# A change to a kernel

A Trainium2 kernel in Tile for eight cores. Each change is traced through the code before it is run; then its result is given, and at the end why.

## The inputs

From the reference program:

~~~python
kernel_name = 'mk_xattn_ffn_d1_seqx_r8_e2d1ea'
~~~

The reference program's inputs, by name, type and shape, before any split over the cores:

~~~text
x: bfloat16 [4, 256, 128]
ctx_768: bfloat16 [4, 1601, 96]
L0_xattn_Wq: bfloat16 [128, 512]
L0_xattn_Wk: bfloat16 [96, 512]
L0_xattn_Wv: bfloat16 [96, 512]
L0_xattn_Wo: bfloat16 [512, 128]
L0_xattn_bo: bfloat16 [128]
L0_ffn_router_w: bfloat16 [128, 8]
L0_ffn_router_b: bfloat16 [8]
L0_ffn_sw1: bfloat16 [128, 256]
L0_ffn_sb1: bfloat16 [256]
L0_ffn_sw2: bfloat16 [256, 128]
L0_ffn_sb2: bfloat16 [128]
L0_ffn_rw1: bfloat16 [8, 128, 256]
L0_ffn_rb1: bfloat16 [8, 256]
L0_ffn_rw2: bfloat16 [8, 256, 128]
L0_ffn_rb2: bfloat16 [8, 128]
~~~

## The kernel

This version passes the check below.

~~~python
from concourse import mybir
import concourse.bass as bass
from concourse.libnrt import PhysicalAddress, get_dma_mask_from_physical, logical_to_physical_core_id
ACT = mybir.ActivationFunctionType
ALU = mybir.AluOpType
BF = mybir.dt.bfloat16
F32 = mybir.dt.float32
U32 = mybir.dt.uint32
I32 = mybir.dt.int32
AX = mybir.AxisListType
def input_shard_spec():
    b = ("core_a", "core_b")
    return {"x": (b, "hbm", None), "ctx_768": (b, None, None)}
def kernel(tc, ins, outs):
    nc = tc.nc
    out = outs[0][:, :, :]
    ins = {k: v[tuple(slice(None) for _ in v.shape)] for k, v in ins.items()}
    x_d = ins["x"][0]
    c_d = ins["ctx_768"][0]
    KL = 65
    SAFE = 230400.0
    with (
        tc.sbuf_pool(name="w", bufs=1) as wp,
        tc.sbuf_pool(name="es", bufs=3) as ep,
        tc.psum_pool(name="big", bufs=2) as big,
        tc.psum_pool(name="opa", bufs=1) as opa,
        tc.psum_pool(name="opb", bufs=1) as opb,
        tc.psum_pool(name="yp", bufs=1) as yp,
        tc.psum_pool(name="mp", bufs=1) as mp,
    ):
        mine = wp.tile([128, 128], BF, name="mine")
        every = nc.dram_tensor("every_rows", [1024, 128], BF)[:, :]
        def sb(name, shape, dt=BF):
            return wp.tile(shape, dt, name=name)
        with tc.collective(replica_groups=[list(range(8))], shared_outs=[every], sems=1) as cc, tc.manual_schedule():
            (recv,) = cc.sems
            V, A, T, P, S = nc.vector, nc.scalar, nc.tensor, nc.gpsimd, nc.sync
            A.preload_act_table_set("natural_log_exp_and_others")
            x_sb = sb("x_sb", [128, 128])
            ctx = sb("ctx", [128, 12, 96])
            ctxl = sb("ctxl", [KL, 96])
            wq = sb("wq", [128, 512])
            wk = sb("wk", [96, 512])
            wv = sb("wv", [96, 512])
            bob = sb("bob", [128, 128])
            rw = sb("rw", [128, 8])
            rb = sb("rb", [128, 8])
            w1 = sb("w1", [128, 9, 256])
            w2 = sb("w2", [128, 9, 256])
            b1 = sb("b1", [128, 256])
            b2 = sb("b2", [128, 128])
            rb2 = sb("rb2", [128, 128])
            cv = c_d[0:1536].rearrange("(p t) c -> p t c", t=12)
            warm = sb("warm", [128, 512])
            V.memset(warm[:], 0.0)
            wkz = sb("wkz", [128, 2, 4, 96])
            woz = sb("woz", [128, 2, 4, 128])
            V.memset(woz[64:128, 0], 0.0)
            V.memset(woz[0:64, 1], 0.0)
            for t_ in (b1, b2, rb2, rb):
                V.memset(t_[:], 0.0)
            S.dma_start(out=x_sb[:], in_=x_d)
            S.dma_start(out=wk[:], in_=ins["L0_xattn_Wk"])
            S.dma_start(out=wq[:], in_=ins["L0_xattn_Wq"])
            S.dma_start(out=ctx[:, 0:4, :], in_=cv[:, 0:4, :])
            S.dma_start(out=wv[:], in_=ins["L0_xattn_Wv"])
            S.dma_start(out=ctx[:, 4:12, :], in_=cv[:, 4:12, :])
            S.dma_start(out=ctxl[:], in_=c_d[1536:1601])
            wo_d = ins["L0_xattn_Wo"].rearrange("(j a p) d -> p a j d", a=2, p=64)
            S.dma_start(out=woz[0:64, 0], in_=wo_d[:, 0])
            S.dma_start(out=woz[64:128, 1], in_=wo_d[:, 1])
            S.dma_start(out=bob[:], in_=ins["L0_xattn_bo"].unsqueeze(0).to_broadcast([128, 128]))
            S.dma_start(out=rw[:], in_=ins["L0_ffn_router_w"])
            S.dma_start(out=rb[0:1, :], in_=ins["L0_ffn_router_b"].unsqueeze(0))
            S.dma_start(out=b1[0:1, :], in_=ins["L0_ffn_sb1"].unsqueeze(0))
            S.dma_start(out=b1[1:9, :], in_=ins["L0_ffn_rb1"])
            S.dma_start(out=b2[0:1, :], in_=ins["L0_xattn_bo"].unsqueeze(0))
            S.dma_start(out=b2[1:2, :], in_=ins["L0_ffn_sb2"].unsqueeze(0))
            S.dma_start(out=rb2[0:8, :], in_=ins["L0_ffn_rb2"])
            S.dma_start(out=w1[:, 0, :], in_=ins["L0_ffn_sw1"])
            S.dma_start(out=w1[:, 1:9, :], in_=ins["L0_ffn_rw1"].rearrange("e d h -> d e h"))
            S.dma_start(out=w2[:, 0, :], in_=ins["L0_ffn_sw2"].rearrange("(p k) d -> p (k d)", k=2))
            S.dma_start(out=w2[:, 1:9, :], in_=ins["L0_ffn_rw2"].rearrange("e (p k) d -> p e (k d)", k=2))
            eps = sb("eps", [128, 1], F32)
            V.memset(eps[:], 1e-5)
            ones = sb("ones", [128, 128])
            V.memset(ones[:], 1.0)
            onesd = sb("onesd", [128, 128])
            V.memset(onesd[:], 1.0 / 128)
            V.memset(wkz[64:128, 0], 0.0)
            V.memset(wkz[0:64, 1], 0.0)
            ident = sb("ident", [128, 128])
            P.memset(ident[:], 0.0)
            P.affine_select(out=ident[:], in_=ident[:], compare_op=ALU.not_equal, fill=1.0,
                            base=0, pattern=[[-1, 128]], channel_multiplier=1)
            ctx1 = sb("ctx1", [128, 13, 97])
            P.memset(ctx1[:, :, 96:97], 1.0)
            iota = sb("iota", [128, 8], F32)
            P.iota(iota[:], pattern=[[1, 8]], base=0, channel_multiplier=0, allow_small_or_imprecise_dtypes=True)
            P.tensor_copy(out=ctx1[:, 0:4, 0:96], in_=ctx[:, 0:4, :])
            P.tensor_copy(out=ctx1[:, 4:12, 0:96], in_=ctx[:, 4:12, :])
            P.tensor_copy(out=ctx1[0:KL, 12, 0:96], in_=ctxl[:])
            rw32 = sb("rw32", [128, 8], F32)
            rbh = sb("rbh", [128, 8])
            xb = sb("xb", [128, 128], F32)
            P.tensor_tensor(out=xb[:], in0=x_sb[:], in1=bob[:], op=ALU.add)
            def dummy(tile, n, w=512):
                for _ in range(n):
                    T.matmul(tile[:, 0, 0:w], lhsT=warm[:, 0:128], rhs=warm[:, 0:w], start=True, stop=True)
            st = sb("st", [128, 6], F32)
            mv = sb("mv", [128, 2], F32)
            rs = sb("rs", [128, 2], F32)
            xn = sb("xn", [128, 128])
            V.bn_stats(out=st[:], in_=x_sb[:])
            V.bn_aggr(out=mv[:], in_=st[:])
            A.activation(out=rs[:, 0:1], in_=mv[:, 1:2], func=ACT.Ln, bias=eps[:])
            A.activation(out=rs[:, 1:2], in_=rs[:, 0:1], func=ACT.Exp, scale=-0.5)
            V.tensor_scalar(out=xn[:], in0=x_sb[:], scalar1=mv[:, 0:1], scalar2=rs[:, 1:2],
                            op0=ALU.subtract, op1=ALU.mult)
            wm = big.tile([128, 2, 512], F32, tag="s", name="wm")
            dummy(wm, 5)
            wvT = sb("wvT", [128, 4, 96])
            xnT = sb("xnT", [128, 128])
            qT = sb("qT", [128, 4, 128])
            ctxT = sb("ctxT", [96, 13, 128])
            qp = sb("qp", [96, 2, 512])
            wk_ps = yp.tile([128, 4, 96], BF, tag="y", name="wk_ps")
            for j in range(4):
                T.transpose(wk_ps[:, j, :], wk[:, j * 128:(j + 1) * 128], ident[0:96, 0:96])
            A.copy(out=wkz[0:64, 0], in_=wk_ps[0:64])
            A.copy(out=wkz[64:128, 1], in_=wk_ps[64:128])
            dummy(wm, 1, 512)
            xn_ps = mp.tile([128, 128], BF, tag="m", name="xn_ps")
            T.transpose(xn_ps[:], xn[:], ident[:])
            V.tensor_copy(out=xnT[:], in_=xn_ps[:])
            wv_ps = opa.tile([128, 4, 96], BF, tag="o", name="wv_ps")
            for j in range(4):
                T.transpose(wv_ps[:, j, :], wv[:, j * 128:(j + 1) * 128], ident[0:96, 0:96])
            q0 = mp.tile([128, 128], F32, tag="m", name="q0")
            q1 = yp.tile([128, 128], F32, tag="y", name="q1")
            q23 = opb.tile([128, 2, 128], F32, tag="o", name="q23")
            T.matmul(q0[:], lhsT=wq[:, 0:128], rhs=xnT[:], start=True, stop=True)
            T.matmul(q1[:], lhsT=wq[:, 128:256], rhs=xnT[:], start=True, stop=True)
            for j in range(2):
                T.matmul(q23[:, j, :], lhsT=wq[:, (2 + j) * 128:(3 + j) * 128], rhs=xnT[:], start=(j == 0), stop=(j == 1))
            V.tensor_copy(out=qT[:, 0, :], in_=q0[:])
            V.tensor_copy(out=wvT[:], in_=wv_ps[:])
            A.copy(out=qT[:, 1, :], in_=q1[:])
            A.copy(out=qT[:, 2:4, :], in_=q23[:])
            c_ps = big.tile([96, 2, 128], BF, tag="s", name="c_ps")
            for t in range(2):
                T.transpose(c_ps[:, t, :], ctx[:, t, :], ident[:])
            V.tensor_copy(out=ctxT[:, 0:2, :], in_=c_ps[:])
            c_ps1 = big.tile([96, 3, 128], BF, tag="s", name="c_ps1")
            def qprime(g, pools):
                res = []
                for par, (pool, tag) in enumerate(pools):
                    ps = pool.tile([96, 2, 128], F32, tag=tag, name=f"qp_ps{g}{par}")
                    for k in range(2):
                        T.matmul(ps[:, k, :], lhsT=wkz[:, par, 2 * g + k, :], rhs=qT[:, 2 * g + k, :], start=(k == 0), stop=(k == 1))
                    res.append(ps)
                return res
            ps = qprime(0, ((mp, "m"), (yp, "y")))
            V.tensor_copy(out=qp[:, 0, 0:256], in_=ps[0][:].rearrange("p a b -> p (a b)"))
            A.copy(out=qp[:, 0, 256:512], in_=ps[1][:].rearrange("p a b -> p (a b)"))
            for t in range(2, 5):
                T.transpose(c_ps1[:, t - 2, :], ctx[:, t, :], ident[:])
            V.tensor_copy(out=ctxT[:, 2:5, :], in_=c_ps1[:])
            q1 = qprime(1, ((opb, "o"), (opa, "o")))
            A.copy(out=qp[:, 1, 0:256], in_=q1[0][:].rearrange("p a b -> p (a b)"))
            V.tensor_copy(out=qp[:, 1, 256:512], in_=q1[1][:].rearrange("p a b -> p (a b)"))
            def ctx_rest():
                c_ps2 = opb.tile([96, 8, 128], BF, tag="o", name="c_ps2")
                for t in range(5, 12):
                    T.transpose(c_ps2[:, t - 5, :], ctx[:, t, :], ident[:])
                T.transpose(c_ps2[:, 7, 0:KL], ctxl[:], ident[0:KL, 0:KL])
                V.tensor_copy(out=ctxT[:, 5:8, :], in_=c_ps2[:, 0:3, :])
                V.tensor_copy(out=ctxT[:, 8:12, :], in_=c_ps2[:, 3:7, :])
                V.tensor_copy(out=ctxT[:, 12, 0:KL], in_=c_ps2[:, 7, 0:KL])
            steps = [(0, (0,))] + [(0, (t, t + 1)) for t in range(1, 12, 2)]
            steps += [(1, (t, t + 1)) for t in range(0, 12, 2)] + [(1, (12,))]
            rows = lambda t: 128 if t < 12 else KL
            s_t = {}
            o_t = {}
            def qk(i):
                g, ts = steps[i]
                s = big.tile([128, 2, 512], F32, tag="s", name=f"s{i}")
                for a, t in enumerate(ts):
                    w = 256 if i == 0 else 512
                    for c in range(0, 512, w):
                        T.matmul(s[0:rows(t), a, c:c + w], lhsT=ctxT[:, t, 0:rows(t)], rhs=qp[:, g, c:c + w], start=True, stop=True)
                s_t[i] = s
            def ex_(i):
                g, ts = steps[i]
                s = s_t[i]
                es = ep.tile([128, 2, 4, 128], BF, tag="es", name=f"es{i}")
                if len(ts) == 2 and ts[1] < 12:
                    A.activation(out=es[:].rearrange("p a h t -> p (a h t)"), in_=s[:].rearrange("p a b -> p (a b)"),
                                 func=ACT.Exp, scale=0.125)
                else:
                    for a, t in enumerate(ts):
                        m = rows(t)
                        A.activation(out=es[0:m, a].rearrange("p h t -> p (h t)"), in_=s[0:m, a, :], func=ACT.Exp, scale=0.125)
                s_t[i] = es
            def oslot(g, h):
                return (o_t[0][0], h) if g == 0 else (o_t[1][h // 2], h % 2)
            def av(i):
                g, ts = steps[i]
                es = s_t[i]
                per = 4 if g == 0 else 2
                for a, t in enumerate(ts):
                    m = rows(t)
                    for h in (0, 1, 2, 3) if i < 13 else (2, 3, 0, 1):
                        o_, k = oslot(g, h)
                        T.matmul(o_[:, k, :], lhsT=es[0:m, a, h, :], rhs=ctx1[0:m, t, :],
                                 start=(t == 0 and k == 0), stop=(t == 12 and k == per - 1))
            gm = sb("gm", [96, 8, 128])
            gmc = sb("gmc", [96, 8, 128])
            gsum = sb("gsum", [96, 8], F32)
            xbc = sb("xbc", [128, 128], F32)
            xhi = sb("xhi", [128, 128])
            xlo = sb("xlo", [128, 128])
            rden = sb("rden", [128, 8], F32)
            on = sb("on", [128, 8, 96])
            onT = sb("onT", [96, 8, 128])
            hold = {}
            sqc = sb("sqc", [128, 13, 96])
            sqq = sb("sqq", [96, 1024])
            sqm = sb("sqm", [96, 512])
            cn = sb("cn", [128, 13], F32)
            nrm = sb("nrm", [128, 2])
            nmx = sb("nmx", [1, 2], F32)
            flag = sb("flag", [1, 1], I32)
            qpf = qp[:].rearrange("p g c -> p (g c)")
            gps = []
            gsv = gsum[:].rearrange("p (g a k) -> p g a k", g=2, a=2)
            def side_gp(par):
                pool, tag = ((mp, "m"), (yp, "y"))[par]
                gp = pool.tile([96, 4, 128], F32, tag=tag, name=f"gp{par}")
                for k in range(4):
                    T.matmul(gp[:, k, :], lhsT=wvT[:, k, :], rhs=woz[:, par, k, :], start=(k == 0), stop=(k == 3))
                gps.append(gp[:].rearrange("p (g k) c -> p g k c", g=2))
                V.tensor_reduce(out=gsv[:, :, par, :], in_=gps[par], axis=AX.X, op=ALU.add)
            def side_gm():
                V.tensor_scalar(out=gsum[:], in0=gsum[:], scalar1=1.0 / 128, scalar2=None, op0=ALU.mult)
                for par in range(2):
                    for g in range(2):
                        gs = slice(4 * g + 2 * par, 4 * g + 2 * par + 2)
                        V.tensor_tensor(out=gmc[:, gs, :], in0=gps[par][:, g], in1=gsum[:, gs].unsqueeze(2).to_broadcast([96, 2, 128]), op=ALU.subtract)
                        P.tensor_tensor(out=gm[:, gs, :], in0=gmc[:, gs, :], in1=gsum[:, gs].unsqueeze(2).to_broadcast([96, 2, 128]), op=ALU.add)
            def recip(o_, h0, n):
                V.reciprocal(out=rden[:, h0:h0 + n], in_=o_[:, :, 96])
            def norm_dve(o_, h0, n):
                V.tensor_tensor(out=on[:, h0:h0 + n, :], in0=o_[:, :, 0:96],
                                in1=rden[:, h0:h0 + n].unsqueeze(2).to_broadcast([128, n, 96]), op=ALU.mult)
            def side(i):
                if i == 0:
                    side_gp(0)
                    side_gp(1)
                    P.memset(cn[:], 0.0)
                    P.tensor_tensor(out=sqq[:], in0=qpf, in1=qpf, op=ALU.mult)
                    P.tensor_tensor(out=sqc[:, 0:12, :], in0=ctx[:], in1=ctx[:], op=ALU.mult)
                    P.tensor_tensor(out=sqc[0:KL, 12, :], in0=ctxl[:], in1=ctxl[:], op=ALU.mult)
                elif i == 3:
                    qn = opb.tile([128, 4], F32, tag="o", name="qn")
                    for j in range(4):
                        T.matmul(qn[:, j:j + 1], lhsT=sqm[:, j * 128:(j + 1) * 128], rhs=ones[0:96, 0:1], start=(j == 0), stop=(j == 3))
                    V.tensor_reduce(out=nrm[:, 0:1], in_=qn[:], axis=AX.X, op=ALU.max)
                elif i == 2:
                    V.tensor_tensor(out=sqm[:], in0=sqq[:, 0:512], in1=sqq[:, 512:1024], op=ALU.max)
                    side_gm()
                elif i == 5:
                    V.tensor_reduce(out=cn[:, 0:12], in_=sqc[:, 0:12, :], axis=AX.X, op=ALU.add)
                    V.tensor_reduce(out=cn[0:KL, 12:13], in_=sqc[0:KL, 12:13, :], axis=AX.X, op=ALU.add)
                    V.tensor_reduce(out=nrm[:, 1:2], in_=cn[:], axis=AX.X, op=ALU.max)
                elif i == 10:
                    nt = mp.tile([128, 2, 128], F32, tag="m", name="nt")
                    for j in range(2):
                        T.matmul(nt[:, j, :], lhsT=nrm[:, j:j + 1].to_broadcast([128, 128]), rhs=ident[:], start=(j == 0), stop=(j == 1))
                    V.tensor_reduce(out=nmx[:], in_=nt[0:1], axis=AX.X, op=ALU.max)
                    V.tensor_scalar(out=flag[:], in0=nmx[:, 0:1], scalar1=nmx[:, 1:2], scalar2=SAFE, op0=ALU.mult, op1=ALU.is_le)
                elif i == 6:
                    recip(o_t[0][0], 0, 4)
                    norm_dve(o_t[0][0], 0, 4)
                    V.tensor_scalar(out=rw32[:], in0=rw[:], scalar1=0.5, scalar2=None, op0=ALU.mult)
                    V.tensor_scalar(out=rbh[:], in0=rb[:], scalar1=0.5, scalar2=None, op0=ALU.mult)
                    st2 = sb("st2", [128, 6], F32)
                    mv2 = sb("mv2", [128, 2], F32)
                    V.bn_stats(out=st2[:], in_=xb[:])
                    V.bn_aggr(out=mv2[:], in_=st2[:])
                    V.tensor_scalar(out=xbc[:], in0=xb[:], scalar1=mv2[:, 0:1], scalar2=None, op0=ALU.subtract)
                    V.tensor_copy(out=xhi[:], in_=xbc[:])
                    V.tensor_tensor(out=xlo[:], in0=xbc[:], in1=xhi[:], op=ALU.subtract)
            qk(0)
            qk(1)
            ctx_rest()
            n = len(steps)
            for i in range(n):
                ex_(i)
                if i + 2 < n:
                    qk(i + 2)
                if i == 0:
                    o_t[0] = [opa.tile([128, 4, 97], F32, tag="o", name="o0")]
                if i == 7:
                    o_t[1] = [opb.tile([128, 2, 97], F32, tag="o", name="o1a"), yp.tile([128, 2, 97], F32, tag="y", name="o1b")]
                av(i)
                side(i)
            hq = []
            def hbias(n):
                for _ in range(n):
                    i = hold.setdefault("hb", 0)
                    hold["hb"] = i + 1
                    g, c, k = i // 4, i // 2 % 2, i % 2
                    if i % 4 == 0:
                        hq.append(big.tile([128, 2, 2, 256], F32, tag="s", name=f"hq{g}"))
                    e0 = 1 + 4 * g + 2 * c
                    T.matmul(hq[g][:, c, k, :], lhsT=b1[:, k::2], rhs=ident[:, e0:e0 + 2].unsqueeze(2).to_broadcast([128, 2, 128]), start=(k == 0), stop=False)
            safe = nc.values_load(flag[0:1, 0:1], min_val=0, max_val=1)
            ctxTf = ctxT[:].rearrange("p t k -> p (t k)")
            with tc.If(safe == 0):
                pf = sb("pf", [128, 13 * 128])
                pT = sb("pT", [128, 13, 128])
                mx = sb("mx", [128, 4], F32)
                ofb = sb("ofb", [128, 8, 97], F32)
                with tc.For_i(0, 8) as hi:
                    s1 = big.tile([128, 1024], F32, tag="s", name="fs1")
                    s2 = big.tile([128, 1024], F32, tag="s", name="fs2")
                    for dst, k0, n in ((s1[:, 0:512], 0, 512), (s1[:, 512:1024], 512, 512), (s2[:, 0:512], 1024, 512), (s2[:, 512:577], 1536, KL)):
                        T.matmul(dst, lhsT=qpf[:, bass.ds(hi * 128, 128)], rhs=ctxTf[:, k0:k0 + n], start=True, stop=True)
                    V.tensor_reduce(out=mx[:, 0:1], in_=s1[:], axis=AX.X, op=ALU.max)
                    V.tensor_reduce(out=mx[:, 1:2], in_=s2[:, 0:577], axis=AX.X, op=ALU.max)
                    V.tensor_tensor(out=mx[:, 2:3], in0=mx[:, 0:1], in1=mx[:, 1:2], op=ALU.max)
                    V.tensor_scalar(out=mx[:, 3:4], in0=mx[:, 2:3], scalar1=-0.125, scalar2=None, op0=ALU.mult)
                    A.activation(out=pf[:, 0:1024], in_=s1[:], func=ACT.Exp, scale=0.125, bias=mx[:, 3:4])
                    A.activation(out=pf[:, 1024:1601], in_=s2[:, 0:577], func=ACT.Exp, scale=0.125, bias=mx[:, 3:4])
                    tp = big.tile([128, 16, 128], BF, tag="s", name="ftp")
                    for t in range(13):
                        T.transpose(tp[0:rows(t), t, :], pf[:, t * 128:t * 128 + rows(t)], ident[:])
                    V.tensor_copy(out=pT[:, 0:12, :], in_=tp[:, 0:12, :])
                    V.tensor_copy(out=pT[0:KL, 12, :], in_=tp[0:KL, 12, :])
                    fo = mp.tile([128, 97], F32, tag="m", name="fo")
                    for t in range(13):
                        T.matmul(fo[:], lhsT=pT[0:rows(t), t, :], rhs=ctx1[0:rows(t), t, :], start=(t == 0), stop=(t == 12))
                    V.tensor_copy(out=ofb[:, bass.ds(hi, 1), :], in_=fo[:].unsqueeze(1))
                recip(ofb[:, 0:4, :], 0, 4)
                norm_dve(ofb[:, 0:4, :], 0, 4)
                V.tensor_copy(out=o_t[1][0][:], in_=ofb[:, 4:6, :])
                V.tensor_copy(out=o_t[1][1][:], in_=ofb[:, 6:8, :])
            recip(o_t[1][1], 6, 2)
            recip(o_t[1][0], 4, 2)
            for h in range(2):
                A.activation(out=on[:, 6 + h, :], in_=o_t[1][1][:, h, 0:96], func=ACT.Copy, scale=rden[:, 6 + h:7 + h])
            norm_dve(o_t[1][0], 4, 2)
            y = opa.tile([128, 128], F32, tag="o", name="y")
            t0 = [big.tile([96, 2, 128], BF, tag="s", name=f"t0{a}") for a in range(2)]
            for j in range(4):
                T.transpose(t0[j // 2][:, j % 2, :], on[:, j, :], ident[:])
            V.tensor_copy(out=onT[:, 0:2, :], in_=t0[0][:])
            A.copy(out=onT[:, 2:4, :], in_=t0[1][:])
            t1a = mp.tile([96, 2, 128], BF, tag="m", name="t1a")
            t1b = yp.tile([96, 2, 128], BF, tag="y", name="t1b")
            for j in range(2):
                T.transpose(t1a[:, j, :], on[:, 4 + j, :], ident[:])
            for j in range(2):
                T.transpose(t1b[:, j, :], on[:, 6 + j, :], ident[:])
            V.tensor_copy(out=onT[:, 4:6, :], in_=t1a[:])
            A.copy(out=onT[:, 6:8, :], in_=t1b[:])
            T.matmul(y[:], lhsT=xhi[:], rhs=ident[:], start=True, stop=False)
            T.matmul(y[:], lhsT=xlo[:], rhs=ident[:], start=False, stop=False)
            for j in range(4):
                T.matmul(y[:], lhsT=gmc[:, j, :], rhs=onT[:, j, :], start=False, stop=False)
            for j in range(4, 8):
                T.matmul(y[:], lhsT=gmc[:, j, :], rhs=onT[:, j, :], start=False, stop=(j == 7))
            fin = opb.tile([128, 1, 128], F32, tag="o", name="fin")
            T.matmul(fin[:, 0, :], lhsT=ident[:], rhs=x_sb[:], start=True, stop=False)
            for j in range(7):
                T.matmul(fin[:, 0, :], lhsT=onT[:, j, :], rhs=gm[:, j, :], start=False, stop=False)
            sq = sb("sq", [128, 128])
            A.activation(out=sq[:], in_=y[:], func=ACT.Square)
            var = mp.tile([128, 512], F32, tag="m", name="var")
            T.matmul(var[:, 0:128], lhsT=onesd[:], rhs=sq[:], start=True, stop=True)
            T.matmul(fin[:, 0, :], lhsT=onT[:, 7, :], rhs=gm[:, 7, :], start=False, stop=False)
            lnv = sb("lnv", [128, 128], F32)
            rsb = sb("rsb", [128, 128], F32)
            A.activation(out=lnv[:], in_=var[:, 0:128], func=ACT.Ln, bias=eps[:])
            A.activation(out=rsb[:], in_=lnv[:], func=ACT.Exp, scale=-0.5)
            A.preload_act_table_set("gelu_and_others")
            xmT = sb("xmT", [128, 128])
            xmT32 = sb("xmT32", [128, 128], F32)
            V.tensor_tensor(out=xmT32[:], in0=y[:], in1=rsb[:], op=ALU.mult)
            V.tensor_copy(out=xmT[:], in_=xmT32[:])
            hbias(8)
            hp = yp.tile([128, 2, 128], F32, tag="y", name="hp")
            for k in range(2):
                T.matmul(hp[:, k, :], lhsT=b1[:, k::2], rhs=ident[:, 0:1].to_broadcast([128, 128]), start=(k == 0), stop=False)
            T.matmul(fin[:, 0, :], lhsT=ones[:], rhs=b2[:], start=False, stop=False)
            lg = mp.tile([128, 512], F32, tag="m", name="lg")
            T.matmul(lg[:, 0:8], lhsT=ones[:], rhs=rbh[:], start=True, stop=False)
            T.matmul(lg[:, 0:8], lhsT=xmT32[:], rhs=rw32[:], start=False, stop=True)
            lgs = sb("lgs", [128, 8], F32)
            m8 = sb("m8", [128, 8], F32)
            mi = sb("mi", [128, 8], U32)
            mf = sb("mf", [128, 2], F32)
            mk = sb("mk", [128, 8], F32)
            th = sb("th", [128, 8], F32)
            de = sb("de", [128, 8], F32)
            exn = sb("exn", [128, 8], F32)
            su = sb("su", [128, 2], F32)
            wt = sb("wt", [128, 8], F32)
            V.tensor_copy(out=lgs[:], in_=lg[:, 0:8])
            V.max(out=m8[:], in_=lg[:, 0:8])
            A.activation(out=th[:], in_=lgs[:], func=ACT.Tanh, bias=m8[:, 0:1], scale=-1.0)
            V.max_index(out=mi[:], in_max=m8[:], in_values=lgs[:])
            V.tensor_copy(out=mf[:], in_=mi[:, 0:2])
            V.tensor_scalar(out=de[:], in0=th[:], scalar1=1.0, scalar2=None, op0=ALU.add)
            V.tensor_scalar(out=mk[:], in0=iota[:], scalar1=mf[:, 0:1], scalar2=None, op0=ALU.is_equal)
            V.reciprocal(out=de[:], in_=de[:])
            V.scalar_tensor_tensor(out=mk[:], in0=iota[:], scalar=mf[:, 1:2], in1=mk[:], op0=ALU.is_equal, op1=ALU.add)
            V.scalar_tensor_tensor(out=exn[:], in0=th[:], scalar=1.0, in1=de[:], op0=ALU.subtract, op1=ALU.mult,
                                   accum_out=su[:, 0:1])
            V.reciprocal(out=su[:, 1:2], in_=su[:, 0:1])
            V.scalar_tensor_tensor(out=wt[:], in0=exn[:], scalar=su[:, 1:2], in1=mk[:], op0=ALU.mult, op1=ALU.mult)
            he = sb("he", [128, 4, 2, 2, 128])
            hs = sb("hs", [128, 2, 128])
            prod = sb("prod", [128, 8, 128])
            s01 = sb("s01", [128, 128])
            def up(c):
                h_ = hq[c // 2]
                for e2 in range(2):
                    for k in range(2):
                        T.matmul(h_[:, c % 2, k, e2 * 128:(e2 + 1) * 128], lhsT=w1[:, 1 + 2 * c + e2, k::2], rhs=xmT[:],
                                 start=False, stop=(e2 == 1 and k == 1))
            o2 = {}
            def down(c):
                pool, tag = ((opa, "o"), (mp, "m"), (big, "s"), (big, "s"))[c]
                o2[c] = pool.tile([128, 2, 128], F32, tag=tag, name=f"o2{c}")
                o_ = o2[c]
                for e2 in range(2):
                    e = 2 * c + e2
                    T.matmul(o_[:, e2, :], lhsT=ident[:, e:e + 1].to_broadcast([128, 128]), rhs=rb2[:], start=(e2 == 0), stop=False)
                for e2 in range(2):
                    for k in range(2):
                        T.matmul(o_[:, e2, :], lhsT=he[:, c, k, e2, :], rhs=w2[:, 1 + 2 * c + e2, k * 128:(k + 1) * 128],
                                 start=False, stop=(e2 == 1 and k == 1))
            def comb(c):
                V.tensor_tensor(out=prod[:, 2 * c:2 * c + 2, :], in0=o2[c][:, :, :],
                                in1=wt[:, 2 * c:2 * c + 2].unsqueeze(2).to_broadcast([128, 2, 128]), op=ALU.mult)
            def acc(c):
                for e2 in range(2):
                    T.matmul(fin[:, 0, :], lhsT=ident[:], rhs=prod[:, 2 * c + e2, :], start=False, stop=False)
            def gelu(c):
                A.activation(out=he[:, c].rearrange("p k e t -> p (k e t)"), in_=hq[c // 2][:, c % 2].rearrange("p k x -> p (k x)"), func=ACT.Gelu)
            def half(e2, pool, tag):
                o_ = pool.tile([128, 128], F32, tag=tag, name=f"o23{e2}")
                e = 6 + e2
                T.matmul(o_[:], lhsT=ident[:, e:e + 1].to_broadcast([128, 128]), rhs=rb2[:], start=True, stop=False)
                for k in range(2):
                    T.matmul(o_[:], lhsT=he[:, 3, k, e2, :], rhs=w2[:, 7 + e2, k * 128:(k + 1) * 128], start=False, stop=(k == 1))
                return o_
            for c in range(4):
                up(c)
            for k in range(2):
                T.matmul(hp[:, k, :], lhsT=w1[:, 0, k::2], rhs=xmT[:], start=False, stop=(k == 1))
            for c in range(3):
                gelu(c)
            for e2 in range(2):
                A.activation(out=he[:, 3, :, e2, :], in_=hq[1][:, 1, :, e2 * 128:(e2 + 1) * 128], func=ACT.Gelu)
            A.activation(out=hs[:].rearrange("p k t -> p (k t)"), in_=hp[:].rearrange("p k t -> p (k t)"), func=ACT.Gelu)
            down(0)
            comb(0)
            P.tensor_tensor(out=s01[:], in0=prod[:, 0, :], in1=prod[:, 1, :], op=ALU.add)
            down(1)
            comb(1)
            down(2)
            comb(2)
            o6 = half(0, opa, "o")
            A.activation(out=prod[:, 6, :], in_=o6[:], func=ACT.Copy, scale=wt[:, 6:7])
            o7 = half(1, big, "s")
            pr7 = sb("pr7", [128, 128], F32)
            V.tensor_scalar(out=pr7[:], in0=o7[:], scalar1=wt[:, 7:8], scalar2=None, op0=ALU.mult)
            acc(1)
            T.matmul(fin[:, 0, :], lhsT=ident[:], rhs=s01[:], start=False, stop=False)
            for k in range(2):
                T.matmul(fin[:, 0, :], lhsT=hs[:, k, :], rhs=w2[:, 0, k * 128:(k + 1) * 128], start=False, stop=False)
            acc(2)
            T.matmul(fin[:, 0, :], lhsT=ident[:], rhs=prod[:, 6, :], start=False, stop=True)
            V.tensor_tensor(out=mine[:], in0=fin[:, 0, :], in1=pr7[:], op=ALU.add)
            for arm in tc.SwitchCoreId([mybir.EngineType.Pool, mybir.EngineType.SP], n=128):
                rank = arm.logical % 8
                first = arm.logical - rank
                cores = [logical_to_physical_core_id(first + k, arm.node_id_4) for k in range(8)]
                masks = [get_dma_mask_from_physical(c, cores[0]) for c in cores]
                to = PhysicalAddress.from_phys(cores[0], node_id=arm.node_id_4)
                cc.remote_dma(every[rank * 128:(rank + 1) * 128, :], mine[:], remote_sem=recv, pid=to.pnc,
                              routing_id=to.rid, dma_engine_mask=masks[rank])
                if rank == 0:
                    cc.wait_inc(recv, sum(m.bit_count() for m in masks), acquire=[every])
                    S.dma_start(out=out.rearrange("b t f -> (b t) f"), in_=every)
~~~

## The check

Each version is built for the chip and then run in the instruction-level simulator with its race detector on. The run must end, and the outputs must be finite and agree with the reference within bounds. A version can fail by a data race, a semaphore race, a deadlock, NaN or inf, wrong values, a read of memory that it has not written, or a refusal by the build. The simulator fills memory that was never written with NaN and refuses most reads of bytes that still belong to an earlier tile. Tile gives a tile its slot at its first write; tiles of one tag take their slots in the order in which the code first writes them, while other ready work may be reordered; a deadlock over slots is found when the kernel is built.

## Change 1, to the kernel above

~~~diff
--- before.py
+++ after.py
@@ -1,6 +1,5 @@
 from concourse import mybir
 import concourse.bass as bass
-from concourse.libnrt import PhysicalAddress, get_dma_mask_from_physical, logical_to_physical_core_id
 ACT = mybir.ActivationFunctionType
 ALU = mybir.AluOpType
 BF = mybir.dt.bfloat16
@@ -29,10 +28,10 @@
         tc.psum_pool(name="mp", bufs=1) as mp,
     ):
         mine = wp.tile([128, 128], BF, name="mine")
-        every = nc.dram_tensor("every_rows", [1024, 128], BF)[:, :]
+        every = wp.tile([128, 8, 128], BF, name="every")
         def sb(name, shape, dt=BF):
             return wp.tile(shape, dt, name=name)
-        with tc.collective(replica_groups=[list(range(8))], shared_outs=[every], sems=1) as cc, tc.manual_schedule():
+        with tc.collective(replica_groups=[list(range(8))], shared_outs=[every[:]], sems=1) as cc, tc.manual_schedule():
             (recv,) = cc.sems
             V, A, T, P, S = nc.vector, nc.scalar, nc.tensor, nc.gpsimd, nc.sync
             A.preload_act_table_set("natural_log_exp_and_others")
@@ -81,6 +80,8 @@
             S.dma_start(out=w1[:, 1:9, :], in_=ins["L0_ffn_rw1"].rearrange("e d h -> d e h"))
             S.dma_start(out=w2[:, 0, :], in_=ins["L0_ffn_sw2"].rearrange("(p k) d -> p (k d)", k=2))
             S.dma_start(out=w2[:, 1:9, :], in_=ins["L0_ffn_rw2"].rearrange("e (p k) d -> p e (k d)", k=2))
+            ctxT = sb("ctxT", [96, 13, 128])
+            V.memset(ctxT[:, 12, 64:128], 0.0)
             eps = sb("eps", [128, 1], F32)
             V.memset(eps[:], 1e-5)
             ones = sb("ones", [128, 128])
@@ -122,7 +123,6 @@
             wvT = sb("wvT", [128, 4, 96])
             xnT = sb("xnT", [128, 128])
             qT = sb("qT", [128, 4, 128])
-            ctxT = sb("ctxT", [96, 13, 128])
             qp = sb("qp", [96, 2, 512])
             wk_ps = yp.tile([128, 4, 96], BF, tag="y", name="wk_ps")
             for j in range(4):
@@ -177,43 +177,42 @@
                 V.tensor_copy(out=ctxT[:, 5:8, :], in_=c_ps2[:, 0:3, :])
                 V.tensor_copy(out=ctxT[:, 8:12, :], in_=c_ps2[:, 3:7, :])
                 V.tensor_copy(out=ctxT[:, 12, 0:KL], in_=c_ps2[:, 7, 0:KL])
-            steps = [(0, (0,))] + [(0, (t, t + 1)) for t in range(1, 12, 2)]
-            steps += [(1, (t, t + 1)) for t in range(0, 12, 2)] + [(1, (12,))]
+            steps = [(0, [(0, 0, 4)])] + [(0, [(t, 0, 4), (t + 1, 0, 4)]) for t in range(1, 12, 2)]
+            steps += [(1, [(t, 0, 4), (t + 1, 0, 4)]) for t in range(0, 8, 2)]
+            steps += [(1, [(t, 0, 2) for t in (8, 9, 10, 11)]), (1, [(12, 0, 2), (8, 2, 2), (9, 2, 2), (10, 2, 2)]),
+                      (1, [(11, 2, 2), (12, 2, 2)])]
             rows = lambda t: 128 if t < 12 else KL
             s_t = {}
             o_t = {}
             def qk(i):
-                g, ts = steps[i]
-                s = big.tile([128, 2, 512], F32, tag="s", name=f"s{i}")
-                for a, t in enumerate(ts):
-                    w = 256 if i == 0 else 512
-                    for c in range(0, 512, w):
-                        T.matmul(s[0:rows(t), a, c:c + w], lhsT=ctxT[:, t, 0:rows(t)], rhs=qp[:, g, c:c + w], start=True, stop=True)
-                s_t[i] = s
+                g, bl = steps[i]
+                s = big.tile([128, 1024], F32, tag="s", name=f"s{i}")
+                off = 0
+                for t, j0, nj in bl:
+                    w = 256 if i == 0 else nj * 128
+                    for c in range(0, nj * 128, w):
+                        T.matmul(s[:, off + c:off + c + w], lhsT=ctxT[:, t, :], rhs=qp[:, g, j0 * 128 + c:j0 * 128 + c + w], start=True, stop=True)
+                    off += nj * 128
+                s_t[i] = (s, off)
             def ex_(i):
-                g, ts = steps[i]
-                s = s_t[i]
-                es = ep.tile([128, 2, 4, 128], BF, tag="es", name=f"es{i}")
-                if len(ts) == 2 and ts[1] < 12:
-                    A.activation(out=es[:].rearrange("p a h t -> p (a h t)"), in_=s[:].rearrange("p a b -> p (a b)"),
-                                 func=ACT.Exp, scale=0.125)
-                else:
-                    for a, t in enumerate(ts):
-                        m = rows(t)
-                        A.activation(out=es[0:m, a].rearrange("p h t -> p (h t)"), in_=s[0:m, a, :], func=ACT.Exp, scale=0.125)
+                s, w = s_t[i]
+                es = ep.tile([128, 1024], BF, tag="es", name=f"es{i}")
+                A.activation(out=es[:, 0:w], in_=s[:, 0:w], func=ACT.Exp, scale=0.125)
                 s_t[i] = es
             def oslot(g, h):
                 return (o_t[0][0], h) if g == 0 else (o_t[1][h // 2], h % 2)
             def av(i):
-                g, ts = steps[i]
+                g, bl = steps[i]
                 es = s_t[i]
                 per = 4 if g == 0 else 2
-                for a, t in enumerate(ts):
+                off = 0
+                for t, j0, nj in bl:
                     m = rows(t)
-                    for h in (0, 1, 2, 3) if i < 13 else (2, 3, 0, 1):
+                    for h in range(j0, j0 + nj):
                         o_, k = oslot(g, h)
-                        T.matmul(o_[:, k, :], lhsT=es[0:m, a, h, :], rhs=ctx1[0:m, t, :],
+                        T.matmul(o_[:, k, :], lhsT=es[0:m, off:off + 128], rhs=ctx1[0:m, t, :],
                                  start=(t == 0 and k == 0), stop=(t == 12 and k == per - 1))
+                        off += 128
             gm = sb("gm", [96, 8, 128])
             gmc = sb("gmc", [96, 8, 128])
             gsum = sb("gsum", [96, 8], F32)
@@ -253,6 +252,9 @@
             def norm_dve(o_, h0, n):
                 V.tensor_tensor(out=on[:, h0:h0 + n, :], in0=o_[:, :, 0:96],
                                 in1=rden[:, h0:h0 + n].unsqueeze(2).to_broadcast([128, n, 96]), op=ALU.mult)
+            def first_t():
+                for j in range(4):
+                    T.transpose(hold["t0"][:, j, :], on[:, j, :], ident[:])
             def side(i):
                 if i == 0:
                     side_gp(0)
@@ -279,6 +281,9 @@
                         T.matmul(nt[:, j, :], lhsT=nrm[:, j:j + 1].to_broadcast([128, 128]), rhs=ident[:], start=(j == 0), stop=(j == 1))
                     V.tensor_reduce(out=nmx[:], in_=nt[0:1], axis=AX.X, op=ALU.max)
                     V.tensor_scalar(out=flag[:], in0=nmx[:, 0:1], scalar1=nmx[:, 1:2], scalar2=SAFE, op0=ALU.mult, op1=ALU.is_le)
+                elif i == 12:
+                    hold["t0"] = opa.tile([96, 4, 128], BF, tag="o", name="t0")
+                    first_t()
                 elif i == 6:
                     recip(o_t[0][0], 0, 4)
                     norm_dve(o_t[0][0], 0, 4)
@@ -346,25 +351,22 @@
                 norm_dve(ofb[:, 0:4, :], 0, 4)
                 V.tensor_copy(out=o_t[1][0][:], in_=ofb[:, 4:6, :])
                 V.tensor_copy(out=o_t[1][1][:], in_=ofb[:, 6:8, :])
+                first_t()
+            recip(o_t[1][0], 4, 2)
+            norm_dve(o_t[1][0], 4, 2)
             recip(o_t[1][1], 6, 2)
-            recip(o_t[1][0], 4, 2)
-            for h in range(2):
-                A.activation(out=on[:, 6 + h, :], in_=o_t[1][1][:, h, 0:96], func=ACT.Copy, scale=rden[:, 6 + h:7 + h])
-            norm_dve(o_t[1][0], 4, 2)
-            y = opa.tile([128, 128], F32, tag="o", name="y")
-            t0 = [big.tile([96, 2, 128], BF, tag="s", name=f"t0{a}") for a in range(2)]
-            for j in range(4):
-                T.transpose(t0[j // 2][:, j % 2, :], on[:, j, :], ident[:])
-            V.tensor_copy(out=onT[:, 0:2, :], in_=t0[0][:])
-            A.copy(out=onT[:, 2:4, :], in_=t0[1][:])
-            t1a = mp.tile([96, 2, 128], BF, tag="m", name="t1a")
-            t1b = yp.tile([96, 2, 128], BF, tag="y", name="t1b")
+            A.activation(out=on[:, 6, :], in_=o_t[1][1][:, 0, 0:96], func=ACT.Copy, scale=rden[:, 6:7])
+            norm_dve(o_t[1][1][:, 1:2], 7, 1)
+            t1a = big.tile([96, 2, 128], BF, tag="s", name="t1a")
+            t1b = big.tile([96, 2, 128], BF, tag="s", name="t1b")
             for j in range(2):
                 T.transpose(t1a[:, j, :], on[:, 4 + j, :], ident[:])
             for j in range(2):
                 T.transpose(t1b[:, j, :], on[:, 6 + j, :], ident[:])
-            V.tensor_copy(out=onT[:, 4:6, :], in_=t1a[:])
-            A.copy(out=onT[:, 6:8, :], in_=t1b[:])
+            V.tensor_copy(out=onT[:, 0:4, :], in_=hold["t0"][:])
+            A.copy(out=onT[:, 4:6, :], in_=t1a[:])
+            V.tensor_copy(out=onT[:, 6:8, :], in_=t1b[:])
+            y = mp.tile([128, 128], F32, tag="m", name="y")
             T.matmul(y[:], lhsT=xhi[:], rhs=ident[:], start=True, stop=False)
             T.matmul(y[:], lhsT=xlo[:], rhs=ident[:], start=False, stop=False)
             for j in range(4):
@@ -377,7 +379,7 @@
                 T.matmul(fin[:, 0, :], lhsT=onT[:, j, :], rhs=gm[:, j, :], start=False, stop=False)
             sq = sb("sq", [128, 128])
             A.activation(out=sq[:], in_=y[:], func=ACT.Square)
-            var = mp.tile([128, 512], F32, tag="m", name="var")
+            var = opa.tile([128, 512], F32, tag="o", name="var")
             T.matmul(var[:, 0:128], lhsT=onesd[:], rhs=sq[:], start=True, stop=True)
             T.matmul(fin[:, 0, :], lhsT=onT[:, 7, :], rhs=gm[:, 7, :], start=False, stop=False)
             lnv = sb("lnv", [128, 128], F32)
@@ -485,14 +487,6 @@
             acc(2)
             T.matmul(fin[:, 0, :], lhsT=ident[:], rhs=prod[:, 6, :], start=False, stop=True)
             V.tensor_tensor(out=mine[:], in0=fin[:, 0, :], in1=pr7[:], op=ALU.add)
-            for arm in tc.SwitchCoreId([mybir.EngineType.Pool, mybir.EngineType.SP], n=128):
-                rank = arm.logical % 8
-                first = arm.logical - rank
-                cores = [logical_to_physical_core_id(first + k, arm.node_id_4) for k in range(8)]
-                masks = [get_dma_mask_from_physical(c, cores[0]) for c in cores]
-                to = PhysicalAddress.from_phys(cores[0], node_id=arm.node_id_4)
-                cc.remote_dma(every[rank * 128:(rank + 1) * 128, :], mine[:], remote_sem=recv, pid=to.pnc,
-                              routing_id=to.rid, dma_engine_mask=masks[rank])
-                if rank == 0:
-                    cc.wait_inc(recv, sum(m.bit_count() for m in masks), acquire=[every])
-                    S.dma_start(out=out.rearrange("b t f -> (b t) f"), in_=every)
+            cc.remote_dma_broadcast_einops(every[:], mine[:], remote_sem=recv, repeat="R (a b) f -> S (R a) b f", sizes={"b": 8})
+            cc.wait_inc(recv, 16, acquire=[every[:]])
+        nc.sync.dma_start(out=out.rearrange("b (x c) f -> (b x) (c f)", c=8), in_=every[:].rearrange("x c f -> x (c f)"))
~~~

### Trace

1. The hunks in order.
 - The `libnrt` import goes.
 - `every` becomes an SBUF tile [128, 8, 128] BF in `wp`, and `shared_outs` takes `every[:]`.
 - `ctxT` is created earlier, and columns 64:128 of block 12 are zeroed.
 - `steps` holds lists of (t, j0, nj); `qk`, `ex_` and `av` use flat [128, 1024] tiles in tags `s` and `es`.
 - `first_t` and `side(12)` add a transpose tile `t0` in `opa`; the fallback calls `first_t()` again.
 - In the tail, `t1a` and `t1b` move to `big`, `y` to `mp` and `var` to `opa`. Head 7 is normalised on Vector.
 - The switch with point-to-point sends is replaced by `remote_dma_broadcast_einops`, a wait for 16, and a store on every core.

2. Names. `logical_to_physical_core_id`, `get_dma_mask_from_physical` and `PhysicalAddress` were used only in the removed switch. `hold = {}` precedes the first call of `side`. `ctxT` is defined before `ctxT[:, 0:2, :]` is written. No name is left dangling.

3. `ctxT` bytes. `qk` now reads `lhsT=ctxT[:, t, :]`, all 128 columns, for t=12 too. The writers of block 12 are `V.memset(ctxT[:, 12, 64:128], 0.0)` and `V.tensor_copy(out=ctxT[:, 12, 0:KL], ...)`, KL = 65. Their union is 0:128. Column 64 is written twice; the memset comes first in the code on the same engine, and Tile tracks the overlap as a write after write. The surviving value is the real context. Blocks 0:2, 2:5, 5:8 and 8:12 come from the other copies. Every column is written.

4. Step count. Group 0 gives 1 + 6 = 7 steps, i = 0..6. Group 1 gives t = 0, 2, 4, 6 as steps 7..10, then steps 11, 12 and 13. The total is 14, so `i == 7` still begins group 1 and `side(6)` still follows the last group 0 step, (11, 12).

5. `qk` by hand.
 - i=0: one block, nj=4, w=256, writing columns 0:256 and 256:512; off ends at 512.
 - i=3: blocks 5 and 6, writing 0:512 and 512:1024, one bank each.
 - i=11: four blocks with w=256 at 0, 256, 512, 768. None crosses column 512.
 - i=12: also four blocks, the first reading `qp[:, 1, 0:256]` and the rest 256:512.
 - i=13: two blocks, off=512.
 Can the several `start=True` matmuls in a bank spoil each other? The Trainium skill's PSUM page says the flag clears bits over the bank, not data. Each product here is a complete single matmul, so nothing later accumulates and all values remain.

6. `ex_` reads `s[:, 0:w]` with w the final off, exactly the columns written on all 128 partitions. Rows 65..127 of block 12 are zero scores from the zero columns, and their exponent is 1. `av` reads `es[0:m, ...]` with m=65 there, so these rows never enter a sum. `es` remains 2048 bytes a partition.

7. `av` by hand. Within a block, off advances by 128 for each h from j0, which matches the `qk` layout. At step 7, t=0: h=0 starts `o1a`, h=1 finds clear bits and overwrites; h=2 starts `o1b`, h=3 overwrites. Heads 0 and 1 get t=0..7 in steps 7..10, 8..11 in step 11 and 12 in step 12. Heads 2 and 3 get 0..7, then 8, 9, 10 in step 12 and 11, 12 in step 13. Each gets thirteen terms once, with k=0 before k=1 at t=12. The sums are complete.

8. `t0` at `side(12)`. Its `opa` slot was held by `o0`, whose last reads are `recip` and `norm_dve` in `side(6)`. The first write of `t0` comes after those reads, and `on[:, 0:4]` is written there too. Size is 4·128·2 = 1024 bytes, inside one bank; each transpose writes 128 even, contiguous elements. The fallback rewrites `on[:, 0:4]` from `ofb` and calls `first_t()` into the same live tile, before the copy to `onT[:, 0:4, :]`. The stale transpose is therefore replaced on that branch.

9. Slots in the tail.
 - `big`: after `s13`, or the fallback's `fs1`, `fs2`, `ftp`, come `t1a`, `t1b`, then `hq0`, `hq1`, then `o22`, `o7`. Each `hq` needs a `t1` copied out, and those copies do not depend on `hq`.
 - `mp`: `nt`, `fo`, `y`, `lg`, `o21`. The last reader of `y` is the multiply producing `xmT32`. The first `lg` matmul is a bias one needing that release; `xmT32` needs only `y` and `rsb`, and `rsb` comes through `var` in `opa`. No cycle.
 - `opa`: `t0`, `var`, `o20`, `o6`. `var` waits on Vector's `t0` copy, which `y` also needs.
 - `yp`: `o1b`, then `hp`; `opb`: `o1a`, then `fin`. Both predecessors are read out before.
 The banks add to 4 + 4 = 8. No deadlock over slots appears.

10. Two engines on `o1b`. Scalar reads head 6 from it while `norm_dve(o_t[1][1][:, 1:2], 7, 1)` reads head 7 on Vector, in the same bank and quadrants. Could these collide, since the PSUM page counts reads against reads? Tile's bank tracker serializes any same-bank pair of two engines within a tensor, so one waits for the other. `recip` on `o1b` supplies `rden[:, 6:8]` first. The shapes [128, 1, 96] agree.

11. Final transposes. `onT` gets 0:4 from `t0`, 4:6 from `t1a`, 6:8 from `t1b`; all eight heads are present before the `y` matmuls. `y` and `fin` keep single groups in their own banks.

12. Exchange layout. "R (a b) f -> S (R a) b f" with b=8 gives a=16: `every[16R + a, b, :]` = row 8a + b of rank R. The store takes output row 8x + c from partition x, slot c; with x = 16R + a this is 128R + 8a + b. That is the row order of the former gather. 8·16 = 128 partitions are filled.

13. Source pattern. "(a b) f" splits the partitions of `mine`. The DMA page warns that a later dimension stepping whole partitions in an SBUF access mis-addresses. Does the helper emit such a pattern? Its lowering is not printed; the source can equally be walked as 128 partitions with the split on the destination side, whose b step lies within a partition. This stays an open risk and not a finding.

14. Count and lifetime. `wait_inc(recv, 16, ...)` fits eight senders at two engine increments each per receiver; the helper's count is not printed. All cores run both send and wait. `every` has its own name in a `bufs=1` pool, so no other tile shares its bytes, and the acquire orders the store after arrival. Each core now stores the whole result; how `out` is held per core is not printed, and the values are identical.

15. Space grows by 2 KiB a partition for `every`, with small tiles otherwise. The largest tiles, `w1` and `w2`, are 4608 bytes each, far below the limit.

16. Weighing. No certain fault was met. The riskiest new access is the broadcast into `every`, closed for layout by the 8x + c mapping and for order by `acquire=[every[:]]`; its lowering and the count of 16 remain the residue. Second is the `o1b` pair, closed by Tile's bank tracking. The forecast is a pass.

Verdict before the run: it passes the check (chance of passing: 83 in 100).

### Result

The version passed the check.

## Why change 1 passed

A near version produced NaN or inf:

~~~text
concourse.bass_interp.WorkerFailure: Worker process crashed during simulation: 2 (exit code 1), 3 (exit code 1), 7 (exit code 1)
Worker 2 raised bass_rust.NonfiniteError: every_rows has 131072 nan elements, 100%
(The other workers' errors are in this exception's `raised`, and on stderr.)
~~~

From that version to this one (the hunks that bear on the fault; 8 others are left out):

~~~diff
--- before.py
+++ after.py
@@ -30,8 +29,8 @@
     ):
         mine = wp.tile([128, 128], BF, name="mine")
-        every = nc.dram_tensor("every_rows", [1024, 128], BF)[:, :]
+        every = wp.tile([128, 8, 128], BF, name="every")
         def sb(name, shape, dt=BF):
             return wp.tile(shape, dt, name=name)
-        with tc.collective(replica_groups=[list(range(8))], shared_outs=[every], sems=1) as cc, tc.manual_schedule():
+        with tc.collective(replica_groups=[list(range(8))], shared_outs=[every[:]], sems=1) as cc, tc.manual_schedule():
             (recv,) = cc.sems
             V, A, T, P, S = nc.vector, nc.scalar, nc.tensor, nc.gpsimd, nc.sync
@@ -486,13 +488,5 @@
             T.matmul(fin[:, 0, :], lhsT=ident[:], rhs=prod[:, 6, :], start=False, stop=True)
             V.tensor_tensor(out=mine[:], in0=fin[:, 0, :], in1=pr7[:], op=ALU.add)
-            for arm in tc.SwitchCoreId([mybir.EngineType.Pool], n=128):
-                rank = arm.logical % 8
-                first = arm.logical - rank
-                cores = [logical_to_physical_core_id(first + k, arm.node_id_4) for k in range(8)]
-                masks = [get_dma_mask_from_physical(c, cores[0]) for c in cores]
-                to = PhysicalAddress.from_phys(cores[0], node_id=arm.node_id_4)
-                cc.remote_dma(every[rank * 128:(rank + 1) * 128, :], mine[:], remote_sem=recv, pid=to.pnc,
-                              routing_id=to.rid, dma_engine_mask=masks[rank])
-                if rank == 0:
-                    cc.wait_inc(recv, sum(m.bit_count() for m in masks), acquire=[every])
-        nc.sync.dma_start(out=out.rearrange("b t f -> (b t) f"), in_=every)
+            cc.remote_dma_broadcast_einops(every[:], mine[:], remote_sem=recv, repeat="R (a b) f -> S (R a) b f", sizes={"b": 8})
+            cc.wait_inc(recv, 16, acquire=[every[:]])
+        nc.sync.dma_start(out=out.rearrange("b (x c) f -> (b x) (c f)", c=8), in_=every[:].rearrange("x c f -> x (c f)"))
~~~

The place where it could break most easily is the final store, which now runs on every core, outside the collective: `nc.sync.dma_start(out=out.rearrange(...), in_=every[:]...)`. It holds only if each core's own `every` is filled. The line that does so is `cc.remote_dma_broadcast_einops(every[:], mine[:], remote_sem=recv, ...)`: this `repeat=` broadcast into the SBUF tile `every` is a push from every sender to every receiver, adding 2 per sender, 16 in all with eight senders (a settled rule). `cc.wait_inc(recv, 16, acquire=[every[:]])` executes nothing itself, but it makes the later read of `every` wait for that count.

The near version shows what this prevents. There `every` is a DRAM tensor on each core, and all arms send to `cores[0]`; only the arm with `rank == 0` declares the wait, yet `in_=every` is read after the switch on all cores. Ranks other than 0 read bytes that no send reached. The message fits: `every_rows has 131072 nan elements, 100%`, and 1024 x 128 = 131072. It names workers 2, 3 and 7.

The passing kernel before the change had the same one-receiver sends, but its store stood inside `if rank == 0:`. The row mapping 8x + c also agrees on both sides, as the pass confirms. The attention edits in the same diff do not bear on that message.

On a chip. No chip run of this version is shown, and a pass in the simulator leaves that open.

The trace in hindsight. Steps 12 and 14 decided it: the row mapping, eight senders at two increments, and the store ordered by `acquire`. The settled rules confirm the 16. The pass settles for the simulator the doubts left open in step 13 on the lowering of the source pattern, and in step 14 on the helper's count; both rested on lines not printed. Step 10 rested on Tile's documented bank tracking. The trace could have said outright that each core reads its own `every`, which is where the near version fails.

To carry over. When a store of gathered data moves from one rank's arm to code that all cores run, check that the sends fill every core's own buffer and that the count is declared on every core before the read.
